# A change to a kernel

A Trainium2 kernel in Tile for eight cores. Each change is traced through the code before it is run; then its result is given, and at the end why.

## The inputs

From the reference program:

~~~python
kernel_name = 'mk_xattn_ffn_d1_seqx_r4_8fc46e'
~~~

The reference program's inputs, by name, type and shape, before any split over the cores:

~~~text
x: bfloat16 [16, 256, 256]
ctx_1024: bfloat16 [16, 256, 256]
L0_xattn_Wq: bfloat16 [256, 256]
L0_xattn_bq: bfloat16 [256]
L0_xattn_Wk: bfloat16 [256, 256]
L0_xattn_bk: bfloat16 [256]
L0_xattn_Wv: bfloat16 [256, 256]
L0_xattn_bv: bfloat16 [256]
L0_xattn_Wo: bfloat16 [256, 256]
L0_xattn_bo: bfloat16 [256]
L0_ffn_router_w: bfloat16 [8, 256]
L0_ffn_router_b: bfloat16 [8]
L0_ffn_expert_w: bfloat16 [8, 256, 256]
L0_ffn_expert_b: bfloat16 [8, 256]
~~~

## The kernel

This version passes the check below. Lines that stand in the diff are not repeated here, as marked.

~~~python
from contextlib import ExitStack
import numpy as np
import ml_dtypes
import concourse.bass as bass
import concourse.tile as tile
from concourse import mybir
from concourse.libnrt import PhysicalAddress
from concourse.replica_groups import get_dma_mask_from_physical, logical_to_physical_core_id
BF = mybir.dt.bfloat16
F32 = mybir.dt.float32
U32 = mybir.dt.uint32
A = mybir.AluOpType
F = mybir.ActivationFunctionType
X = mybir.AxisListType.X
# ... lines 15 to 21 stand in the diff
    ident = np.eye(128, dtype=np.float32)
    perm = ident[:, swap]
    d = e % 16
    inv = 1.0 / 10000.0 ** (2.0 * (d % 8) / 16.0)
    ang = inv[:, None] * np.arange(256)[None, :]
    cos, sin = np.cos(ang), np.sin(ang) * np.where(d < 8, -1.0, 1.0)[:, None]
    par = (e // 16) % 2
    pm = np.stack([par == 0, par == 1], 1).astype(np.float32)
    c0 = np.concatenate([ident, perm], 1).astype(ml_dtypes.bfloat16)
    c1 = np.concatenate([cos, sin], 1).astype(ml_dtypes.bfloat16)
    iota = np.tile(np.arange(8, dtype=np.uint32).view(np.float32), (128, 1))
    c2 = np.concatenate([pm, iota], 1)
    return c0, c1, c2
class Sched:
    LAT = {"T": 0.2, "V": 0.1, "S": 0.1, "P": 0.1, "X": 0.0}
# ... lines 37 to 42 stand in the diff
    def op(self, name, engs, dur, fn, deps, alloc=None, free=None, cls="G", late=False, bonus=0.0):
        alts = [(engs, dur)] if isinstance(engs, str) else engs
        assert name not in self.ops and name not in self.src, name
        self.ops[name] = dict(name=name, alts=alts, fn=fn, deps=deps, alloc=alloc, free=free, cls=cls, late=late, bonus=bonus, idx=len(self.ops))
    def run(self):
        ops, src = self.ops, self.src
        users = {}
        for o in ops.values():
            for d in o["deps"]:
                assert d in ops or d in src, (o["name"], d)
                users.setdefault(d, []).append(o["name"])
        cp = {}
        def path(n):
            if n not in cp:
                a = ops[n]["alts"][0]
                cp[n] = a[1] + self.LAT[a[0]] + max([path(m) for m in users.get(n, [])] + [ops[n]["bonus"]])
            return cp[n]
        for n in ops:
            path(n)
        end, eng_of = dict(src), {}
        free_at = {e: self.avail.get(e, 0.0) for e in "TVSPX"}
        bank_at = {f"{c}{i}": 0.0 for c, k in (("S", 2), ("G", 4)) for i in range(k)}
        held = set()
        todo, order = set(ops), []
        while todo:
            cand = []
            for n in todo:
                o = ops[n]
                if any(d not in end for d in o["deps"]):
                    continue
                best = None
                for e, dur in o["alts"]:
                    t = free_at[e] if e != "X" else 0.0
                    for d in o["deps"]:
                        lat = 0.0 if d in src else (0.06 if e == eng_of[d] == "T" else self.LAT[eng_of[d]] + (0.03 if e == eng_of[d] == "V" else 0.0))
                        t = max(t, end[d] + lat)
                    bk = None
                    if o["alloc"]:
                        fr = [(max(bank_at[k], t), k) for k in bank_at if k[0] in o["cls"] and k not in held]
                        if not fr:
                            continue
                        t, bk = min(fr)
                    if best is None or t + dur < best[1] + best[2]:
                        best = (e, t, dur, bk)
                if best:
                    cand.append((best, n))
            assert cand, ("stuck", sorted(todo)[:10], held)
            tmin = min(c[0][1] for c in cand)
            best, n = max((c for c in cand if c[0][1] <= tmin + 0.12), key=lambda c: (not ops[c[1]]["late"], cp[c[1]], -ops[c[1]]["idx"]))
            e, t, dur, bk = best
            o = ops[n]
            todo.remove(n)
# ... lines 95 to 103 stand in the diff
            if bk:
                held.add(bk)
                self.bank[o["alloc"]] = bk
            if o["free"]:
                k = self.bank[o["free"]]
                held.discard(k)
                bank_at[k] = t + dur + 0.1
            order.append((t, len(order), n, e, dict(self.bank)))
        self.bank_log = order
        full = dict(self.bank)
        self.bank.clear()
        self.bank.update(full)
        for t, _, n, e, _b in sorted(order, key=lambda r: (r[0], r[1])):
            if n is None:
                self.fill(e)
# ... lines 119 to 125 stand in the diff
    c0, c1, c2 = (nc.inline_tensor(t, name=f"ktab{i}") for i, t in enumerate(_tables()))
    x, ctx, out = ins["x"], ins["ctx_1024"], outs[0]
    outv = out[:, :, :].rearrange("(r c) (q p) d -> c q p r d", c=2, p=128)
    with ExitStack() as es:
        cp = es.enter_context(tc.sbuf_pool(name="cst", bufs=1))
        wk = es.enter_context(tc.sbuf_pool(name="wk", bufs=3))
        sm = es.enter_context(tc.sbuf_pool(name="sm", bufs=3))
        pp = es.enter_context(tc.psum_pool(name="pp", bufs=1))
        def w2(name):
            return ins[name][:, :].rearrange("(g p) d -> p g d", p=128)
        def t2(ap):
            return ap.rearrange("(q p) d -> p q d", p=128)
        banks = {f"S{i}": pp.tile([128, 1024], F32, name=f"S{i}") for i in range(2)}
        banks.update({f"G{i}": pp.tile([128, 512], F32, name=f"G{i}") for i in range(4)})
        k0 = cp.tile([128, 2, 128], BF, name="k0")
        tab = cp.tile([128, 2, 256], BF, name="tab")
        kf = cp.tile([128, 10], F32, name="kf")
        xs = [cp.tile([128, 2, 256], BF, name=f"xs{b}") for b in range(2)]
# ... lines 144 to 152 stand in the diff
        EW = cp.tile([128, 8, 2, 256], BF, name="EW")
        recv = cp.tile([128, 4, 8, 256], BF, name="recv")
# ... lines 155 to 161 stand in the diff
        def sel(r, n):
            return ident[:, r : r + 1].to_broadcast([128, n])
        pmask = kf[:, 0:2]
        iotau = kf[:, 2:10].bitcast(U32)
        es.enter_context(tc.manual_schedule())
        SP = nc.sync
        SP.dma_start(out=xs[0][:], in_=t2(x[0]))
        S.dma_start(out=k0[:], in_=c0[:, :].rearrange("p (a b) -> p a b", a=2))
        V.memset(wz[:], 0.0)
        SP.dma_start(out=cs[0][:], in_=t2(ctx[0]))
        P.dma_start(out=wraw["k"][:], in_=w2("L0_xattn_Wk"))
        V.memset(ball[:], 0.0)
        V.memset(bal2[:], 0.0)
        V.memset(mh[:], -0.5)
        SP.dma_start(out=wraw["q"][:], in_=w2("L0_xattn_Wq"))
        S.dma_start(out=ball[BK : BK + 1, :], in_=ins["L0_xattn_bk"][:].unsqueeze(0))
        P.dma_start(out=ball[BQ : BQ + 1, :], in_=ins["L0_xattn_bq"][:].unsqueeze(0))
        SP.dma_start(out=tab[:], in_=c1[:, :].rearrange("p (a b) -> p a b", a=2))
        SP.dma_start(out=kf[:], in_=c2[:, :])
        SP.dma_start(out=wraw["v"][:], in_=w2("L0_xattn_Wv"))
        SP.dma_start(out=bal2[BV : BV + 1, :], in_=ins["L0_xattn_bv"][:].unsqueeze(0))
# ... lines 183 to 201 stand in the diff
            elif eng == "S":
# ... lines 203 to 208 stand in the diff
        B = sch.bank
        def fb(name):
            return banks[B[name]][:, 0:512]
        def hb(name):
# ... lines 213 to 219 stand in the diff
        kr = [sb(f"kr{b}") for b in range(2)]
        qT = [sb(f"qr{b}") for b in range(2)]
        kz = [sb(f"kz{b}", (128, 2, 2, 256)) for b in range(2)]
        vT = sb("vT")
        stx = [cp.tile([128, 6], F32, name=f"st{u}") for u in range(4)]
        mvx = [cp.tile([128, 8], F32, name=f"mv{u}") for u in range(4)]
        ys = [cp.tile([128, 256], BF, name=f"y{u}") for u in range(4)]
        VS512 = [("V", 0.33), ("S", 0.48)]
# ... lines 228 to 241 stand in the diff
                for k in range(2):
                    for dc in range(2):
                        T.transpose(tv[:, dc, k, :], src[:, k, dc * 128 : dc * 128 + 128], ident)
            op(name + ".t", "T", 0.26, pe, deps + ["k0"], alloc=name)
            op(name, VS512, 0, lambda e: cpy(e, dst[:, :, 0:256], hb(name)[:, 0:512].rearrange("p (c q) -> p c q", c=2)), [name + ".t"], free=name)
        def xprep(b, eng):
            for q in range(2):
                u = 2 * b + q
                m = mvx[u]
                def stats(e, u=u, q=q):
                    V.bn_stats(stx[u][:], xs[b][:, q, :])
                def aggr(e, u=u, m=m):
                    V.bn_aggr(m[:, 0:2], stx[u][:])
                def rstd(e, m=m):
                    P.tensor_scalar(m[:, 2:3], m[:, 1:2], 1e-5, None, A.add)
                    P.tensor_tensor(m[:, 3:4], m[:, 2:3], mh[:, 0:1], A.pow)
                def norm(e, m=m, q=q):
                    if e == "V":
                        V.tensor_scalar(xh[b][:, q, :], xs[b][:, q, :], m[:, 0:1], m[:, 3:4], A.subtract, A.mult)
                    else:
                        P.tensor_scalar(xh[b][:, q, :], xs[b][:, q, :], m[:, 5:6], m[:, 3:4], A.add, A.mult)
                def neg(e, m=m):
                    P.tensor_scalar(m[:, 5:6], m[:, 0:1], -1.0, None, A.mult)
                op(f"bn{u}", "V", 0.34, stats, [f"x{b}"])
                op(f"ag{u}", "V", 0.08, aggr, [f"bn{u}"])
                op(f"rs{u}", "P", 0.8, rstd, [f"ag{u}"])
                if eng == "P":
                    op(f"ng{u}", "P", 0.18, neg, [f"ag{u}"])
# ... lines 270 to 298 stand in the diff
                else:
                    P.tensor_scalar(kz[b][:, g, par, :], kr[b][:, g, :], pmask[:, par : par + 1], 1.0, A.mult, A.mult)
            for par in range(2):
# ... lines 302 to 321 stand in the diff
                return fb(name).rearrange("p (k e) -> p k e", k=2)
            def pe(e):
                pv = view()
                for k in range(2):
                    for dc in range(2):
                        T.matmul(pv[:, k, :], lhsT=ctxT[b][:, dc, k * 128 : k * 128 + 128], rhs=vT[:, dc, :], start=dc == 0, stop=False)
                    T.matmul(pv[:, k, :], lhsT=sel(BV, 128), rhs=bal2[:], start=False, stop=True)
            op(name + ".p", "T", 0.75, pe, ["WvT", f"cT{b}", "bv"], alloc=name)
            op(name, [("V", 0.6), ("S", 0.48)], 0, lambda e: cpy(e, vx[b][:, :, :, 0:16], view().rearrange("p k (h d) -> p k h d", d=16)), [name + ".p"], free=name)
        rm = cp.tile([8, 2], F32, name="rm")
        rc = cp.tile([8, 256], BF, name="rc")
        rcT = cp.tile([128, 2, 8], BF, name="rcT")
        boT = cp.tile([128, 2], BF, name="boT")
        woX = cp.tile([128, 2, 264], BF, name="woX")
        cb = cp.tile([128, 16], F32, name="cb")
        t0 = cp.tile([128, 4, 8], F32, name="t0")
        def router():
            op("r0", "V", 0.34, lambda e: V.tensor_reduce(rm[:, 0:1], rw[:], X, A.add), ["rw"])
            op("r1", "V", 0.07, lambda e: V.tensor_scalar(rm[:, 1:2], rm[:, 0:1], 1.0 / 256.0, None, A.mult), ["r0"])
            op("r2", "V", 0.2, lambda e: V.tensor_scalar(rc[:], rw[:], rm[:, 1:2], None, A.subtract), ["r1"])
            def pe1(e):
                t = hb("RT")
                for dc in range(2):
                    T.transpose(t[:, 256 + dc * 8 : 264 + dc * 8], rc[:, dc * 128 : dc * 128 + 128], ident[0:8, 0:8])
                    T.transpose(t[:, dc * 128 : dc * 128 + 128], bal2[:, dc * 128 : dc * 128 + 128], ident)
            op("r3", "T", 0.4, pe1, ["r2", "bo", "bv", "k0"], alloc="RT")
            op("r4", "V", 0.08, lambda e: V.tensor_copy(rcT[:].rearrange("p c e -> p (c e)"), hb("RT")[:, 256:272]), ["r3"])
            op("r5", "V", 0.08, lambda e: V.tensor_copy(boT[:], hb("RT")[:, 0:256].rearrange("p (c e) -> p c e", c=2)[:, :, BO]), ["r3", "r4"], free="RT")
            def pe2(e):
                ps = fb("RP")
                for dc in range(2):
                    for oc in range(2):
                        T.matmul(ps[:, dc * 8 : dc * 8 + 8], lhsT=wraw["o"][:, oc, dc * 128 : dc * 128 + 128], rhs=rcT[:, oc, :], start=oc == 0, stop=oc == 1)
                for oc in range(2):
                    T.matmul(ps[:, 16:24], lhsT=boT[:, oc : oc + 1].to_broadcast([128, 128]), rhs=rcT[:, oc, :], start=oc == 0, stop=oc == 1)
                T.matmul(ps[:, 24:32], lhsT=sel(BR, 128), rhs=bal2[:, 0:8], start=True, stop=True)
                for u in range(4):
                    b, q = divmod(u, 2)
                    o = 32 + u * 8
                    for dc in range(2):
                        T.matmul(ps[:, o : o + 8], lhsT=xhT[b][:, dc, q * 128 : q * 128 + 128], rhs=rcT[:, dc, :], start=dc == 0, stop=dc == 1)
            op("r6", "T", 0.4, pe2, ["r5", "wo", "xT0", "xT1"], alloc="RP")
            op("r7", "V", 0.08, lambda e: V.tensor_copy(woX[:, :, 256:264], fb("RP")[:, 0:16].rearrange("p (c e) -> p c e", c=2)), ["r6"])
            op("r8", "V", 0.08, lambda e: V.tensor_copy(cb[:], fb("RP")[:, 16:32]), ["r6"])
            def tz(e):
                for u in range(4):
                    o = 32 + u * 8
                    V.scalar_tensor_tensor(t0[:, u, :], fb("RP")[:, o : o + 8], mvx[u][:, 4:5], cb[:, 0:8], A.mult, A.add)
            op("r9", "V", 0.6, tz, ["r7", "r8", "sd0", "sd1", "sd2", "sd3"], free="RP")
        pts = [cp.tile([128, 2, 2, 2, 128], BF, name=f"pt{i}") for i in range(4)]
        def step(n):
            u, s = divmod(n, 4)
            b, qc = divmod(u, 2)
            g, jp = divmod(s, 2)
            pt = pts[n % 4]
            def scv():
                return banks[B[f"sc{n}"]][:].rearrange("p (r a k q) -> p r a k q", r=2, a=2, k=2)
            def score(e):
                sc = scv()
                for par in range(2):
                    for kc in range(2):
                        for rt in range(2):
                            j = 2 * jp + rt
                            T.matmul(
                                sc[:, rt, par, kc, :],
                                lhsT=kz[b][32 * j : 32 * j + 32, g, par, kc * 128 : kc * 128 + 128],
                                rhs=qT[b][32 * j : 32 * j + 32, g, qc * 128 : qc * 128 + 128],
                                start=True, stop=True, tile_position=(32 * j, 0),
                            )
            def pv(e):
                o_ps = fb(f"o{u}")[:, 0:272].rearrange("p (h d) -> p h d", d=17)
                for rt in range(2):
                    for par in range(2):
                        h = 8 * g + 2 * (2 * jp + rt) + par
                        for kc in range(2):
                            T.matmul(o_ps[:, h, :], lhsT=pt[:, rt, par, kc, :], rhs=vx[b][:, kc, h, :], start=kc == 0, stop=kc == 1)
            op(f"sc{n}", "T", 0.38, score, [f"kz{b}{g}0", f"kz{b}{g}1", f"Q{u}"] + ([f"sc{n - 1}"] if n else []), alloc=f"sc{n}", cls="S")
            op(f"ex{n}", "S", 0.91, lambda e: S.activation(pt[:], scv(), F.Exp, scale=0.25), [f"sc{n}"] + ([f"pv{n - 4}"] if n >= 4 else []), free=f"sc{n}")
            op(f"pv{n}", "T", 0.30, pv, [f"ex{n}", f"V{b}"] + ([f"pv{n - 1}"] if n else []), alloc=f"o{u}" if s == 0 else None)
        def tail(u, last=False):
            b, qc = divmod(u, 2)
            cls = "GS" if last else "G"
            f = lambda name, w, dt=F32: cp.tile([128, w], dt, name=f"{name}{u}")
            rec, s6, mv, rs, lg = f("rec", 16), f("s6", 6), f("mw", 4), f("rz", 2), f("lg", 8)
            mx, ix, sw, oh, mr, ex = f("mx", 8), f("ix", 8, U32), f("sw", 6), f("oh", 8), f("mr", 8), f("ex", 8)
            on, x2, xg = f("on", 256, BF), f("x2", 256), cp.tile([128, 4, 256], BF, name=f"xg{u}")
            oT, mT, xT = cp.tile([128, 2, 128], BF, name=f"oT{u}"), f("mT", 128, BF), cp.tile([128, 4, 2, 128], BF, name=f"xgT{u}")
            N = lambda s: f"{s}_{u}"
            ov = lambda: fb(f"o{u}")[:, 0:272].rearrange("p (h d) -> p h d", d=17)
            pw = lambda: fb(N("w"))
            op(N("rec"), "V", 0.17, lambda e: V.reciprocal(rec[:], ov()[:, :, 16]), [f"pv{4 * u + 3}"])
            op(N("on"), "V", 0.34, lambda e: V.tensor_tensor(on[:].rearrange("p (h d) -> p h d", d=16), ov()[:, :, 0:16], rec[:].unsqueeze(2).to_broadcast([128, 16, 16]), A.mult), [N("rec")], free=f"o{u}")
            def t_o(e):
                for dc in range(2):
                    T.transpose(hb(N("w"))[:, 528 + dc * 128 : 656 + dc * 128], on[:, dc * 128 : dc * 128 + 128], ident)
            op(N("oTt"), "T", 0.15, t_o, [N("on")], alloc=N("w"), cls=cls)
            op(N("oT"), VS256, 0, lambda e: cpy(e, oT[:].rearrange("p c e -> p (c e)"), hb(N("w"))[:, 528:784]), [N("oTt")])
            def wo(e):
                ps = pw()
                T.matmul(ps[:, 0:256], lhsT=sel(BO, 128), rhs=bal2[:], start=True, stop=False)
                T.matmul(ps[:, 0:256], lhsT=ident, rhs=xs[b][:, qc, :], start=False, stop=False)
                for dc in range(2):
                    T.matmul(ps[:, 0:256], lhsT=oT[:, dc, :], rhs=woX[:, dc, 0:256], start=False, stop=dc == 1)
                for dc in range(2):
                    T.matmul(ps[:, 256:264], lhsT=oT[:, dc, :], rhs=woX[:, dc, 256:264], start=dc == 0, stop=dc == 1)
            op(N("wo"), "T", 0.55, wo, [N("oT"), "WoT", "r9"])
# ... lines 428 to 463 stand in the diff
                    T.transpose(hb(N("c"))[:, i : i + 128], xg[:, g, dc * 128 : dc * 128 + 128], ident)
            for g in range(4):
                op(N(f"xt{g}"), "T", 0.13, lambda e, g=g: xt(e, g), [N(f"xg{g}")] + ([N("xt0")] if g else []), alloc=N("c") if g == 0 else None, cls=cls)
            xf = xT[:].rearrange("p g c q -> p (g c q)")
            if last:
                for h in range(2):
                    op(N(f"xe{h}"), VS512, 0, lambda e, h=h: cpy(e, xf[:, 512 * h : 512 * h + 512], hb(N("c"))[:, 512 * h : 512 * h + 512]), [N(f"xt{g}") for g in range(4)] + ([N("xe0")] if h else []), free=N("c") if h else None)
                xe = [N("xe0"), N("xe0"), N("xe1"), N("xe1")]
            else:
# ... lines 473 to 491 stand in the diff
        sch.avail["P"] = 2.2
# ... lines 493 to 515 stand in the diff
            )
        op("bc", "P", 0.3, bcast, ["ewT"])
        op("bcw", "X", 4.5, lambda e: None, ["bc"])
        op("EW", "T", 0.1, lambda e: cc.wait_inc(cc.sems[4], 16, acquire=[EW[:]]), ["bcw"])
# ... lines 520 to 529 stand in the diff
            step(n)
        for u in range(4):
# ... lines 532 to 557 stand in the diff
~~~

## The check

Each version is built for the chip and then run in the instruction-level simulator with its race detector on. The run must end, and the outputs must be finite and agree with the reference within bounds. A version can fail by a data race, a semaphore race, a deadlock, NaN or inf, wrong values, a read of memory that it has not written, or a refusal by the build. The simulator fills memory that was never written with NaN and refuses most reads of bytes that still belong to an earlier tile. Tile gives a tile its slot at its first write; tiles of one tag take their slots in the order in which the code first writes them, while other ready work may be reordered; a deadlock over slots is found when the kernel is built. The race detector takes semaphore waits and drains, with what follows from them, as order. Queue order serves between TensorE's matmuls and transposes, except in the row-tile case below; on another engine it does not order a compute instruction's write after an earlier compute instruction's read, whatever the distance. It also counts as data races, when nothing orders them, two engines on one PSUM bank and 32-partition quadrant, reads included; two matmuls from different row tiles of one tiling mode into one bank and quadrant; and two Pool instructions in which different Q7 cores both read or both write the same 16 partitions, the cores being counted from each operand's start partition. A wait on an engine's compute instruction covers its earlier compute instructions. Most reads of SBUF or PSUM bytes last written under another tensor's name are refused, padding included.

## Change 1, to the kernel above

~~~diff
--- before.py
+++ after.py
@@ -15,7 +15,7 @@
 ET = mybir.EngineType
 def input_shard_spec():
     s = (("core_a", "core_b", "hbm"), None, None)
-    return {"x": s, "ctx_1024": s, "L0_ffn_expert_w": s}
+    return {"x": s, "ctx_1024": s, "L0_ffn_expert_w": s, "L0_ffn_expert_b": (s[0], None)}
 def _tables():
     e = np.arange(128)
     swap = (e // 16) * 16 + (e % 16 + 8) % 16
@@ -37,6 +37,7 @@
     def __init__(self):
         self.ops, self.bank = {}, {}
         self.src = {}
+        self.nfill = self.nmiss = 0
         self.avail = {}
     def source(self, name, t):
         self.src[name] = t
@@ -95,9 +96,11 @@
             if e == "T" and self.fill:
                 g = free_at["T"]
                 spare = [k for k in bank_at if k not in held and k != bk and bank_at[k] <= g]
-                while t - g > 0.3 and spare:
+                while t - g > 0.2 and spare:
                     order.append((g, len(order), None, spare[-1], None))
-                    g += 0.23
+                    self.nfill += 1
+                    g += 0.25
+                self.nmiss += t - g > 0.2
             if e != "X":
                 free_at[e] = t + dur
             end[n], eng_of[n] = t + dur, e
@@ -119,7 +122,7 @@
             else:
                 ops[n]["fn"](e)
         self.length = max(end.values())
-        print("PRED", self.length)
+        print("PRED", self.length, self.nfill, self.nmiss)
 def kernel(tc, ins, outs):
     nc = tc.nc
     V, S, P, T = nc.vector, nc.scalar, nc.gpsimd, nc.tensor
@@ -144,9 +147,8 @@
         cs = [cp.tile([128, 2, 256], BF, name=f"cs{b}") for b in range(2)]
         wraw = {n: cp.tile([128, 2, 256], BF, name=f"w{n}") for n in "qkvo"}
         ball = cp.tile([128, 256], BF, name="ball")
-        ballr = cp.tile([128, 256], BF, name="ballr")
         bal2 = cp.tile([128, 256], BF, name="bal2")
-        eb = cp.tile([128, 512], BF, name="eb")
+        ebc = cp.tile([128, 2], BF, name="ebc")
         rw = cp.tile([8, 256], BF, name="rw")
         ew = cp.tile([128, 2, 256], BF, name="ew")
         ewT = cp.tile([128, 2, 256], BF, name="ewT")
@@ -155,7 +157,6 @@
         mh = cp.tile([128, 2], F32, name="mh")
         wz = cp.tile([128, 512], BF, name="wz")
         vx = [cp.tile([128, 2, 16, 17], BF, name=f"vx{b}") for b in range(2)]
-        mbs = [cp.tile([128, 128], BF, name=f"mb{u}") for u in range(4)]
         ident, perm = k0[:, 0, :], k0[:, 1, :]
         BQ, BK = range(2)
         BV, BO, BR = range(3)
@@ -183,19 +184,12 @@
         SP.dma_start(out=cs[1][:], in_=t2(ctx[1]))
         SP.dma_start(out=xs[1][:], in_=t2(x[1]))
         SP.dma_start(out=ew[:], in_=ins["L0_ffn_expert_w"][0].rearrange("(c p) d -> p c d", p=128))
+        SP.dma_start(out=ebc[:], in_=ins["L0_ffn_expert_b"][0].rearrange("(c p) -> p c", p=128))
         SP.dma_start(out=bal2[BO : BO + 1, :], in_=ins["L0_xattn_bo"][:].unsqueeze(0))
         SP.dma_start(out=bal2[BR : BR + 1, 0:8], in_=ins["L0_ffn_router_b"][:].unsqueeze(0))
         SP.dma_start(out=rw[:], in_=ins["L0_ffn_router_w"][:, :])
         SP.dma_start(out=wraw["o"][:], in_=w2("L0_xattn_Wo"))
         cc = es.enter_context(tc.collective(replica_groups=[list(range(8))], shared_outs=[recv[:], EW[:]], sems=5))
-        def late_setup():
-            P.memset(eb[:], 0.0)
-            SP.dma_start(
-                out=eb[0:4, :].rearrange("g (j o) -> g j o", j=2),
-                in_=ins["L0_ffn_expert_b"][:, :].rearrange("(j g) o -> g j o", j=2),
-            )
-            for u in range(4):
-                P.memset(mbs[u][:], 0.0)
         def cpy(eng, o, i):
             if eng == "V":
                 V.tensor_copy(o, i)
@@ -203,6 +197,32 @@
                 S.activation(o, i, F.Copy)
             else:
                 P.tensor_copy(o, i)
+        def gather(units, final):
+            for arm in tc.SwitchCoreId([ET.Pool, ET.SP] if final else [ET.Pool], n=128):
+                node = arm.pa.node_id
+                rank = arm.logical % 8
+                base = arm.logical - rank
+                dst = logical_to_physical_core_id(base, node)
+                to = PhysicalAddress.from_phys(dst, node_id=node)
+                if rank:
+                    mask = get_dma_mask_from_physical(arm.pa.phys, dst)
+                    for u in units:
+                        cc.remote_dma(recv[:, u, rank, :], ys[u][:], remote_sem=cc.sems[u], pid=to.pnc, routing_id=to.rid, dma_engine_mask=mask)
+                elif not final:
+                    cc.wait_entry_barrier(synchronizes=[recv[:]])
+                else:
+                    total = 0
+                    for r in range(1, 8):
+                        src = logical_to_physical_core_id(base + r, node)
+                        total += bin(get_dma_mask_from_physical(src, dst)).count("1")
+                    cc.wait_entry_barrier(synchronizes=[recv[:]])
+                    for u in (0, 1, 2, "o", 3):
+                        if u == "o":
+                            for v in range(4):
+                                SP.dma_start(out=outv[v // 2, v % 2][:, 0, :], in_=ys[v][:])
+                            continue
+                        cc.wait_inc(cc.sems[u], total, acquire=[recv[:, u]])
+                        SP.dma_start(out=outv[u // 2, u % 2][:, 1:8, :], in_=recv[:, u, 1:8, :])
         sch = Sched()
         sch.fill = lambda k: T.matmul(banks[k][:, 0:512], lhsT=wz[:, 0:128], rhs=wz[:], start=True, stop=True)
         op = sch.op
@@ -213,7 +233,8 @@
             return banks[B[name]][:, 0:512].bitcast(BF)
         def sb(name, shape=(128, 2, 256)):
             return cp.tile(list(shape), BF, name=name)
-        wT = {n: sb(f"{n}T", (128, 2, 2, 2, 128)) for n in "qk"}
+        wT = {n: sb(f"{n}T") for n in "qk"}
+        bcol = cp.tile([128, 2, 2], F32, name="bcol")
         ctxT = [sb(f"cT{b}") for b in range(2)]
         xhT = [sb(f"xT{b}") for b in range(2)]
         xh = [sb(f"xh{b}") for b in range(2)]
@@ -228,14 +249,12 @@
         VS256 = [("V", 0.20), ("S", 0.27)]
         for n, t in dict(x0=2.4, k0=2.9, c0=3.2, wk=3.6, bqk=3.7, wq=4.0, tab=4.4, kf=4.45, wv=5.05, bv=5.1, c1=5.85, x1=6.25, ew=6.65, bo=7.0, rw=7.4, wo=8.1).items():
             sch.source(n, t)
-        def w_T(n, g):
+        def bias_cols():
             def pe(e):
-                tv = hb(f"W{n}{g}")[:, 0:512].rearrange("p (s c e) -> p s c e", s=2, c=2)
-                for s, m in enumerate((ident, perm)):
-                    for dc in range(2):
-                        T.transpose(tv[:, s, dc, :], wraw[n][:, g, dc * 128 : dc * 128 + 128], m)
-            op(f"W{n}{g}.t", "T", 0.26, pe, [f"w{n}", "k0"], alloc=f"W{n}{g}")
-            op(f"W{n}{g}", VS512, 0, lambda e: cpy(e, wT[n][:, g].rearrange("p s c e -> p (s c e)"), hb(f"W{n}{g}")[:, 0:512]), [f"W{n}{g}.t"], free=f"W{n}{g}")
+                for dc in range(2):
+                    T.transpose(hb("bcol")[:, dc * 128 : dc * 128 + 128], ball[:, dc * 128 : dc * 128 + 128], ident)
+            op("bcol.t", "T", 0.13, pe, ["bqk", "k0"], alloc="bcol")
+            op("bcol", "V", 0.08, lambda e: V.tensor_copy(bcol[:], hb("bcol")[:, 0:256].rearrange("p (c r) -> p c r", c=2)[:, :, 0:2]), ["bcol.t"], free="bcol")
         def tr4(name, src, dst, deps):
             def pe(e):
                 tv = hb(name)[:, 0:512].rearrange("p (c k q) -> p c k q", c=2, k=2)
@@ -270,29 +289,31 @@
                 op(f"xh{u}", eng, 0.26 if eng == "V" else 0.53, norm, [f"rs{u}"] + ([f"ng{u}"] if eng == "P" else []))
                 op(f"sd{u}", "P", 0.14, lambda e, m=m: P.tensor_tensor(m[:, 4:5], m[:, 2:3], m[:, 3:4], A.mult), [f"rs{u}"])
             tr4(f"xT{b}", xh[b], xhT[b], [f"xh{2 * b}", f"xh{2 * b + 1}"])
-        def rope(name, src, tb, res, evac, add, four, deps, outs_):
-            v = (lambda t: t[:].rearrange("p g (s c) -> p g s c", s=2)) if four else (lambda t: t[:])
-            pick = (lambda t, s: v(t)[:, :, s, :]) if four else (lambda t, s: v(t)[:, s, :])
-            tmp = sb(name + "tm")
-            if evac == "S":
-                raw = sb(name + "rw")
-                op(name + ".e", "S", 0.48, lambda e: S.activation(v(raw), src(), F.Copy), deps, free=name)
-                op(name + ".m", "V", 0.34, lambda e: V.tensor_tensor(v(tmp), v(raw), tb, A.mult), [name + ".e", "tab"])
-            else:
-                op(name + ".m", "V", 0.60, lambda e: V.tensor_tensor(v(tmp), src(), tb, A.mult), deps + ["tab"], free=name)
-            alts = [("V", 0.2), ("P", 0.62)] if add == "VP" else add
-            op(name, alts, 0.2, lambda e: (V if e == "V" else P).tensor_tensor(res, pick(tmp, 0), pick(tmp, 1), A.add), [name + ".m"])
+        def rope(name, cls, src, nblk, bsel, cosb, sinb, res, evac, add, mm, deps):
+            w = 256 // nblk
+            raw, tm1, tm2 = (cp.tile([128, nblk, w], BF, name=f"{name}{x}") for x in "rcs")
+            view = lambda k: fb(name)[:, k * 256 : k * 256 + 256].rearrange("p (n w) -> p n w", n=nblk)
+            op(name + ".p", "T", 0.12 * 2 * (1 if nblk == 1 else 1.1), lambda e: mm(view(0)), deps, alloc=name, cls=cls)
+            def ev(e):
+                for i in range(nblk):
+                    bp = bcol[:, bsel[i][0], bsel[i][1] : bsel[i][1] + 1]
+                    if e == "S":
+                        S.activation(raw[:, i, :], view(0)[:, i, :], F.Identity, bias=bp)
+                    else:
+                        V.tensor_scalar(raw[:, i, :], view(0)[:, i, :], bp, None, A.add)
+            op(name + ".e", evac, 0.3, ev, [name + ".p", "bcol"])
+            op(name + ".r", "T", 0.13, lambda e: T.matmul(fb(name)[:, 256:512], lhsT=perm, rhs=raw[:].rearrange("p n w -> p (n w)"), start=True, stop=True), [name + ".e", "k0"])
+            op(name + ".c", [("V", 0.2), ("P", 0.62)] if add == "VP" else [("P", 0.62)] if add == "P" else [("V", 0.2)], 0,
+               lambda e: (V if e == "V" else P).tensor_tensor(tm1[:], raw[:], cosb, A.mult), [name + ".e", "tab"])
+            op(name + ".s", "V", 0.34, lambda e: V.tensor_tensor(tm2[:], view(1), sinb, A.mult), [name + ".r", "tab"], free=name)
+            op(name, [("V", 0.2), ("P", 0.62)] if add == "VP" else [("P", 0.62)] if add == "P" else [("V", 0.2)], 0,
+               lambda e: (V if e == "V" else P).tensor_tensor(res, tm1[:], tm2[:], A.add), [name + ".c", name + ".s"])
         def k_all(b, g, evac, add, mask, cls="G"):
             name = f"K{b}{g}"
-            def pe(e):
-                ps = fb(name).rearrange("p (s q) -> p s q", s=2)
-                for s in range(2):
-                    for dc in range(2):
-                        T.matmul(ps[:, s, :], lhsT=wT["k"][:, g, s, dc, :], rhs=ctxT[b][:, dc, :], start=dc == 0, stop=False)
-                    bl = ball if s == 0 else ballr
-                    T.matmul(ps[:, s, :], lhsT=bl[:, g * 128 : g * 128 + 128], rhs=sel(BK, 256), start=False, stop=True)
-            op(name + ".p", "T", 0.75, pe, [f"Wk{g}", f"cT{b}", "blr"], alloc=name, cls=cls)
-            rope(name, lambda: fb(name).rearrange("p (s q) -> p s q", s=2), tab[:], kr[b][:, g, :], evac, add, False, [name + ".p"], None)
+            def mm(ps):
+                for dc in range(2):
+                    T.matmul(ps[:, 0, :], lhsT=wT["k"][:, dc, g * 128 : g * 128 + 128], rhs=ctxT[b][:, dc, :], start=dc == 0, stop=dc == 1)
+            rope(name, cls, None, 1, [(g, BK)], tab[:, 0:1, :], tab[:, 1:2, :], kr[b][:, g : g + 1, :], evac, add, mm, ["Wk", f"cT{b}"])
             def km(e, par):
                 if e == "V":
                     V.tensor_scalar(kz[b][:, g, par, :], kr[b][:, g, :], pmask[:, par : par + 1], None, A.mult)
@@ -302,20 +323,13 @@
                 op(f"kz{b}{g}{par}", mask, 0.2, lambda e, par=par: km(e, par), [name, "kf"])
         def q_all(u, evac, add, cls="G"):
             b, q = divmod(u, 2)
-            name = f"Q{u}"
-            def view():
-                return fb(name).rearrange("p (g s q) -> p g s q", g=2, s=2)
-            def pe(e):
-                ps = view()
+            sl = slice(q * 128, q * 128 + 128)
+            def mm(ps):
                 for g in range(2):
-                    for s in range(2):
-                        for dc in range(2):
-                            T.matmul(ps[:, g, s, :], lhsT=wT["q"][:, g, s, dc, :], rhs=xhT[b][:, dc, q * 128 : q * 128 + 128], start=dc == 0, stop=False)
-                        bl = ball if s == 0 else ballr
-                        T.matmul(ps[:, g, s, :], lhsT=bl[:, g * 128 : g * 128 + 128], rhs=sel(BQ, 128), start=False, stop=True)
-            op(name + ".p", "T", 0.75, pe, ["Wq0", "Wq1", f"xT{b}", "blr"], alloc=name, cls=cls)
-            tb = tab[:, :, q * 128 : q * 128 + 128].unsqueeze(1).to_broadcast([128, 2, 2, 128])
-            rope(name, view, tb, qT[b][:, :, q * 128 : q * 128 + 128], evac, add, True, [name + ".p"], None)
+                    for dc in range(2):
+                        T.matmul(ps[:, g, :], lhsT=wT["q"][:, dc, g * 128 : g * 128 + 128], rhs=xhT[b][:, dc, sl], start=dc == 0, stop=dc == 1)
+            cosb, sinb = (tab[:, i : i + 1, sl].to_broadcast([128, 2, 128]) for i in range(2))
+            rope(f"Q{u}", cls, None, 2, [(0, BQ), (1, BQ)], cosb, sinb, qT[b][:, :, sl], evac, add, mm, ["Wq", f"xT{b}"])
         def v_all(b):
             name = f"V{b}"
             def view():
@@ -428,36 +442,35 @@
             op(N("bn"), "V", 0.34, lambda e: V.bn_stats(s6[:], pw()[:, 0:256]), [N("wo")])
             op(N("x2"), "S", 0.27, lambda e: S.activation(x2[:], pw()[:, 0:256], F.Copy), [N("wo"), N("bn")])
             op(N("ag"), "V", 0.08, lambda e: V.bn_aggr(mv[:, 0:2], s6[:]), [N("bn")])
-            op(N("lg"), "V", 0.08, lambda e: V.tensor_tensor(lg[:], pw()[:, 256:264], t0[:, u, :], A.add), [N("wo"), N("bn")])
-            op(N("nm"), "V", 0.07, lambda e: V.tensor_scalar(mv[:, 2:3], mv[:, 0:1], -1.0, None, A.mult), [N("ag")])
+            op(N("lg"), "V", 0.08, lambda e: V.tensor_tensor(lg[:], pw()[:, 256:264], t0[:, u, :], A.add), [N("wo"), N("bn"), N("x2")], free=N("w"))
             def rstd(e):
                 P.tensor_scalar(rs[:, 1:2], mv[:, 1:2], 1e-5, None, A.add)
                 P.tensor_tensor(rs[:, 0:1], rs[:, 1:2], mh[:, 0:1], A.pow)
+            def shift(e):
+                P.tensor_tensor(mv[:, 2:3], rs[:, 1:2], rs[:, 0:1], A.mult)
+                P.tensor_tensor(mv[:, 3:4], mv[:, 2:3], mv[:, 0:1], A.subtract)
             op(N("rs"), "P", 0.8, rstd, [N("ag")])
+            op(N("nm"), "P", 0.35, shift, [N("rs")])
             op(N("lz"), "V", 0.14, lambda e: V.scalar_tensor_tensor(lg[:], lg[:], rs[:, 0:1], cb[:, 8:16], A.mult, A.add), [N("lg"), N("rs"), "r8"])
             op(N("mx"), "V", 0.33, lambda e: V.max_with_indices(mx[:], ix[:], lg[:]), [N("lz")])
-            op(N("oh"), "V", 0.08, lambda e: V.tensor_tensor(oh[:], iotau, ix[:, 0:1].to_broadcast([128, 8]), A.is_equal), [N("mx"), "kf"])
+            op(N("mk"), "V", 0.08, lambda e: V.scalar_tensor_tensor(oh[:, 0:4], ix[:, 0:1].to_broadcast([128, 4]), 3, iotau[:, 0:4], A.bitwise_and, A.is_equal), [N("mx"), "kf"])
             op(N("nx"), "V", 0.07, lambda e: V.tensor_scalar(sw[:, 0:1], mx[:, 0:1], -1.0, None, A.mult), [N("mx")])
-            op(N("mk"), "V", 0.07, lambda e: V.tensor_tensor(oh[:, 0:4], oh[:, 0:4], oh[:, 4:8], A.add), [N("oh")])
             op(N("mr"), "V", 0.13, lambda e: V.tensor_scalar(mr[:, 0:4], oh[:, 0:4], rs[:, 0:1], None, A.mult), [N("mk")])
-            op(N("mn"), "V", 0.13, lambda e: V.tensor_scalar(mr[:, 4:8], mr[:, 0:4], mv[:, 2:3], None, A.mult), [N("mr"), N("nm")])
-            op(N("mb"), "P", 0.13, lambda e: P.tensor_copy(mbs[u][:, 0:4], oh[:, 0:4]), [N("mk"), "late"])
+            op(N("mn"), "V", 0.13, lambda e: V.tensor_scalar(mr[:, 4:8], mr[:, 0:4], mv[:, 3:4], None, A.mult), [N("mr"), N("nm")])
             def xgf(e, g):
                 o, i = xg[:, g, :], x2[:]
                 if e == "V":
-                    V.tensor_scalar(o, i, mv[:, 0:1], mr[:, g : g + 1], A.subtract, A.mult)
+                    V.tensor_scalar(o, i, mv[:, 3:4], mr[:, g : g + 1], A.add, A.mult)
                 elif e == "S":
                     S.activation(o, i, F.Identity, bias=mr[:, 4 + g : 5 + g], scale=mr[:, g : g + 1])
                 else:
-                    P.tensor_scalar(o, i, mv[:, 2:3], mr[:, g : g + 1], A.add, A.mult)
+                    P.tensor_scalar(o, i, mv[:, 3:4], mr[:, g : g + 1], A.add, A.mult)
             for g in range(4):
                 op(N(f"xg{g}"), [("P", 0.53), ("V", 0.33), ("S", 0.49)], 0, lambda e, g=g: xgf(e, g), [N("x2"), N("mr"), N("mn")])
             op(N("ex"), "S", 0.29, lambda e: S.activation(ex[:], lg[:], F.Exp, bias=sw[:, 0:1], accum_out=sw[:, 2:3]), [N("nx")])
             op(N("sr"), "V", 0.08, lambda e: V.reciprocal(sw[:, 3:4], sw[:, 2:3]), [N("ex")])
             op(N("a1"), "V", 0.07, lambda e: V.scalar_tensor_tensor(sw[:, 5:6], ix[:, 0:1], 4.0, sw[:, 3:4], A.is_ge, A.mult), [N("sr")])
             op(N("a0"), "V", 0.07, lambda e: V.tensor_tensor(sw[:, 4:5], sw[:, 3:4], sw[:, 5:6], A.subtract), [N("a1")])
-            op(N("mTt"), "T", 0.07, lambda e: T.transpose(hb(N("w"))[:, 784:912], mbs[u][:], ident), [N("mb")])
-            op(N("mT"), [("V", 0.13), ("S", 0.17)], 0, lambda e: cpy(e, mT[:], hb(N("w"))[:, 784:912]), [N("mTt"), N("lg"), N("x2")], free=N("w"))
             def xt(e, g):
                 for dc in range(2):
                     i = (2 * g + dc) * 128
@@ -473,19 +486,27 @@
                 op(N("xe"), [("V", 0.6), ("S", 0.9)], 0, lambda e: cpy(e, xf, hb(N("c"))), [N(f"xt{g}") for g in range(4)], free=N("c"))
                 xe = [N("xe")] * 4
             ew4 = EW[:].rearrange("p (j g) c o -> p g c j o", j=2)
-            op(N("ym"), "T", 0.23, lambda e: T.matmul(fb(N("y")), lhsT=mT[:], rhs=eb[:], start=True, stop=False), [N("mT"), "eb"], alloc=N("y"), cls=cls)
-            def ymm(e, g):
-                for dc in range(2):
-                    T.matmul(fb(N("y")), lhsT=xT[:, g, dc, :], rhs=ew4[:, g, dc], start=False, stop=g == 3 and dc == 1)
-            for g in range(4):
-                op(N(f"y{g}"), "T", 0.46, lambda e, g=g: ymm(e, g), [xe[g], N(f"y{g - 1}") if g else N("ym"), "EW"])
-            op(N("z0"), "V", 0.4, lambda e: V.scalar_tensor_tensor(x2[:], fb(N("y"))[:, 0:256], sw[:, 4:5], x2[:], A.mult, A.add), [N("y3"), N("a0")] + [N(f"xg{g}") for g in range(4)])
-            op(N("z1"), "V", 0.4, lambda e: V.scalar_tensor_tensor(ys[u][:], fb(N("y"))[:, 256:512], sw[:, 5:6], x2[:], A.mult, A.add), [N("z0")], free=N("y"), bonus=4.0 * (3 - u))
-        bv4 = ball[:].rearrange("p (h s e) -> p h s e", s=2, e=8)
-        br4 = ballr[:].rearrange("p (h s e) -> p h s e", s=2, e=8)
-        def blr(e):
-            for s in range(2):
-                P.tensor_copy(br4[:, :, s, :], bv4[:, :, 1 - s, :])
+            def ymm(e, g, j):
+                for dc in range(2):
+                    T.matmul(fb(N("y"))[:, j], lhsT=xT[:, g, dc, :], rhs=ew4[:, g, dc], start=g == 0 and dc == 0, stop=g == 3 and dc == 1)
+            def ymj(e, g, j):
+                for dc in range(2):
+                    T.matmul(fb(N(f"y{j}_"))[:, 0:256], lhsT=xT[:, g, dc, :], rhs=ew4[:, g, dc, j, :], start=g == 0 and dc == 0, stop=g == 3 and dc == 1)
+            xgs = [N(f"xg{g}") for g in range(4)]
+            if last:
+                for j in range(2):
+                    for g in range(4):
+                        d = N(f"y{j}_{g - 1}") if g else (N("y0_3") if j else N("a0"))
+                        op(N(f"y{j}_{g}"), "T", 0.25, lambda e, g=g, j=j: ymj(e, g, j), [xe[g], d, "EW"], alloc=N(f"y{j}_") if g == 0 else None, cls=cls)
+                y0, y1 = (lambda: fb(N("y0_"))[:, 0:256]), (lambda: fb(N("y1_"))[:, 0:256])
+                d0, d1, f0, f1 = N("y0_3"), N("y1_3"), N("y0_"), N("y1_")
+            else:
+                for g in range(4):
+                    op(N(f"y{g}"), "T", 0.5, lambda e, g=g: ymm(e, g, slice(0, 512)), [xe[g], "EW"] + ([N(f"y{g - 1}")] if g else []), alloc=N("y") if g == 0 else None, cls=cls)
+                y0, y1 = (lambda: fb(N("y"))[:, 0:256]), (lambda: fb(N("y"))[:, 256:512])
+                d0, d1, f0, f1 = N("y3"), N("y3"), None, N("y")
+            op(N("z0"), "V", 0.4, lambda e: V.scalar_tensor_tensor(x2[:], y0(), sw[:, 4:5], x2[:], A.mult, A.add), [d0, N("a0")] + xgs, free=f0)
+            op(N("z1"), "V", 0.4, lambda e: V.scalar_tensor_tensor(ys[u][:], y1(), sw[:, 5:6], x2[:], A.mult, A.add), [N("z0"), d1], free=f1, bonus=4.0 * (3 - u))
         def ones(e):
             for b in range(2):
                 P.memset(vx[b][:, :, :, 16:17], 1.0)
@@ -493,23 +514,34 @@
         sch.avail["S"] = 3.0
         sch.avail["V"] = 0.9
         sch.avail["T"] = 3.0
-        op("blr", "P", 0.46, blr, ["bqk"])
         op("ones", "P", 0.3, ones, [], late=True)
-        op("late", "P", 1.1, lambda e: late_setup(), [], late=True)
-        op("eb", "X", 2.0, lambda e: None, ["late"])
-        for g in range(2):
-            w_T("k", g)
+        EV = [("S", 0.3), ("V", 0.34)]
+        EV2 = [("S", 0.42), ("V", 0.44)]
         tr4("cT0", cs[0], ctxT[0], ["c0"])
+        tr4("Wk", wraw["k"], wT["k"], ["wk"])
+        bias_cols()
         xprep(0, "V")
-        for g in range(2):
-            w_T("q", g)
-        k_all(0, 0, "V", "V", [("V", 0.2), ("P", 0.45)], cls="S")
-        q_all(0, "S", "V", cls="S")
-        k_all(0, 1, "V", "V", [("V", 0.2), ("P", 0.45)])
+        tr4("Wq", wraw["q"], wT["q"], ["wq"])
+        k_all(0, 0, EV, "V", [("V", 0.2), ("P", 0.45)], cls="S")
+        q_all(0, EV2, "V", cls="S")
+        k_all(0, 1, EV, "V", [("V", 0.2), ("P", 0.45)])
         tr4("WvT", wraw["v"], vT, ["wv"])
         v_all(0)
-        q_all(1, "S", "V")
-        tr4("ewT", ew, ewT, ["ew"])
+        q_all(1, EV2, "VP")
+        ews = cp.tile([128, 2], F32, name="ews")
+        ewc = cp.tile([128, 2], F32, name="ewc")
+        ew2 = sb("ew2")
+        op("es", "V", 0.6, lambda e: V.tensor_reduce(ews[:], ew[:], X, A.add), ["ew"])
+        op("ed", "V", 0.07, lambda e: V.tensor_tensor(ewc[:], ebc[:], ews[:], A.subtract), ["es"])
+        op("ec", "V", 0.07, lambda e: V.tensor_scalar(ewc[:], ewc[:], 1.0 / 256.0, None, A.mult), ["ed"])
+        def ewadd(e, c):
+            if e == "V":
+                V.tensor_scalar(ew2[:, c, :], ew[:, c, :], ewc[:, c : c + 1], None, A.add)
+            else:
+                P.tensor_scalar(ew2[:, c, :], ew[:, c, :], ewc[:, c : c + 1], 1.0, A.add, A.mult)
+        for c in range(2):
+            op(f"ew2{c}", [("V", 0.2), ("P", 0.5)], 0, lambda e, c=c: ewadd(e, c), ["ec"])
+        tr4("ewT", ew2, ewT, ["ew20", "ew21"])
         def bcast(e):
             cc.remote_dma_broadcast_einops(
                 EW[:].rearrange("p r c o -> p r (c o)"), ewT[:].rearrange("p c o -> p (c o)"), remote_sem=cc.sems[4], repeat="R p f -> S p R f"
@@ -520,10 +552,10 @@
         tr4("cT1", cs[1], ctxT[1], ["c1"])
         xprep(1, "P")
         for g in range(2):
-            k_all(1, g, "V", "P", [("P", 0.45)])
+            k_all(1, g, EV, "VP", [("V", 0.2), ("P", 0.45)])
         v_all(1)
-        q_all(2, "S", "VP")
-        q_all(3, "S", "VP")
+        q_all(2, EV2, "VP")
+        q_all(3, EV2, "VP")
         router()
         tr4("WoT", wraw["o"], woX, ["wo"])
         for n in range(16):
@@ -532,26 +564,6 @@
             tail(u, u == 3)
         for _ in range(6):
             T.matmul(banks["G3"][:], lhsT=wz[:, 0:128], rhs=wz[:], start=True, stop=True)
+        op("snd", "P", 1.2, lambda e: gather((0, 1), False), ["z1_0", "z1_1"], late=True)
         sch.run()
-        for us in ((0, 1, 2, 3),):
-            for arm in tc.SwitchCoreId([ET.Pool, ET.SP], n=128):
-                node = arm.pa.node_id
-                rank = arm.logical % 8
-                base = arm.logical - rank
-                dst = logical_to_physical_core_id(base, node)
-                to = PhysicalAddress.from_phys(dst, node_id=node)
-                if rank:
-                    mask = get_dma_mask_from_physical(arm.pa.phys, dst)
-                    for u in us:
-                        cc.remote_dma(recv[:, u, rank, :], ys[u][:], remote_sem=cc.sems[u], pid=to.pnc, routing_id=to.rid, dma_engine_mask=mask)
-                else:
-                    total = 0
-                    for r in range(1, 8):
-                        src = logical_to_physical_core_id(base + r, node)
-                        total += bin(get_dma_mask_from_physical(src, dst)).count("1")
-                    cc.wait_entry_barrier(synchronizes=[recv[:]])
-                    for u in us:
-                        nc.sync.dma_start(out=outv[u // 2, u % 2][:, 0, :], in_=ys[u][:])
-                    for u in us:
-                        cc.wait_inc(cc.sems[u], total, acquire=[recv[:, u]])
-                        nc.sync.dma_start(out=outv[u // 2, u % 2][:, 1:8, :], in_=recv[:, u, 1:8, :])
+        gather((2, 3), True)
~~~

### Trace

1. The diff, hunk by hunk.
 - Shard spec: `L0_ffn_expert_b` becomes sharded on dim 0.
 - Sched: counters, the fill threshold and the fill step.
 - Tiles: `ballr`, `eb` and `mbs` go; `ebc` [128,2] BF comes.
 - DMA: one SP load into `ebc`; `late_setup` goes.
 - `gather(units, final)` replaces the closing loop: `recv`, `ys`, `cc.sems[0..3]`, `outv`.
 - `wT` becomes [128,2,256]; `bcol` F32 [128,2,2] is new; `bias_cols` replaces `w_T`.
 - `rope`, `k_all`, `q_all`: the rotation becomes a matmul with `perm` into columns 256:512 of the same bank.
 - `tail`: mask, shift, earlier free of `w`, no `ym`; unit 3 uses two y banks.
 - Setup: `ews`, `ewc`, `ew2`; `snd` on Pool.

2. Sched. Does a filler matmul strike a live bank? `spare` excludes held banks, the new `bk`, and banks with `bank_at[k] > g`. Fills and allocating matmuls share the TensorE queue, and Tile tracks the bank's readers. A step of 0.25 can overrun `t` by little, which changes timing only.

3. Removed names. `blr`, `late`, `eb` and `mb` were dependencies of K, Q, `eb`, `mb`, `mTt` and `ym`, all rewritten or removed in the diff. `mT` is still allocated in an unchanged line and never touched. A tile without a write takes no slot.

4. Weights. `tr4("Wk", wraw["k"], ...)` transposes `src[:, k, dc*128:...]` to `tv[:, dc, k, :]`. So `wT["k"][:, dc, g*128:+128]` is input chunk dc by output block g, and that is the `lhsT` slice read. The shape fits `dst[:, :, 0:256]`.

5. Bias columns. `ball` is zeroed over all 128 rows, and rows BQ=0 and BK=1 are loaded. After the transpose, column r of chunk c is bias row r, and `[:, :, 0:2]` copies both. `bcol[:, g, BK]` for K and `bcol[:, i, BQ]` for Q match. The bf16 transposes have unit step and even length, which the Trainium skill's PSUM page allows.

6. `rope` and accumulation. For Q0: g=0 runs dc=0 (start), dc=1 (stop) on columns 0:128, then g=1 on 128:256. Does the second start harm the first? The PSUM page says `first_mm` clears bits and not data, and g=0 has finished. `.r` then starts on 256:512 after `.e` has copied 0:256 to `raw`. No group is open.

7. Bank conflict in `rope`? `.e` reads the bank on V or S after `.p`; `.r` depends on `.e`; `.s` reads after `.r` and frees. `.c` reads only SBUF, so Pool may run it. `perm` is a symmetric swap matrix, so `lhsT=perm` rotates correctly, and sin carries the sign. The bias enters before the rotation and so is rotated too, as `ballr` did. Shapes are K [128,1,256] and Q [128,2,128], with cos broadcast over the two blocks.

8. Expert bias. With xn normalised, its sum over d is 0. `ewc = (b - sum W)/256` is added to every W element, and xg becomes mask·(xn + 1). The product is W·xn + sum W + 256·ewc = W·xn + b. Is xg really xn+1? `shift` gives `mv[2] = (var+eps)·rstd = std` and `mv[3] = std - mean`; `(x2 + mv[3])·mask·rstd` is xn + 1. The S form uses `mr[4+g] = mr[g]·mv[3]`, the same value. Rounding W' to bf16 adds an error of the usual size.

9. `ebc` layout: `"(c p) -> p c"` gives output c*128+p, matching `ew` and `ews`. Index [0] takes the single sharded row. The load has a strided last dim, which the DMA page calls one descriptor per element: slow, and 256 in all, far below 65,535. `ew2` is fully written per c before `tr4("ewT", ew2, ...)`.

10. Mask line: `ix` broadcast, `bitwise_and` 3, then `is_equal` with `iotau[:, 0:4]`, output F32. Expert 6 gives 6&3=2, group 2, and `ew4`'s `(j g)` has g = index mod 4. The meaning is right. Is mixing a bitwise op with a comparison legal? The Trainium skill's VectorE operand page describes raw-bit mode, where a scalar is a raw pattern and bits pass unconverted. It does not say whether a comparison may follow in that mode. This stays open, as a possible refusal or wrong mask.

11. `tail` bank `w`: after the removal of `mT` the readers are `bn`, `x2`, `lg`. `lg` depends on `wo`, `bn` and `x2`, so freeing there is the last use. V and S reads of one bank are ordered by `x2` needing `bn` and `lg` needing `x2`.

12. y. Units 0 to 2: start at g=0, dc=0, stop at g=3, dc=1, over 512 columns. Unit 3: `y0_` and `y1_` are separate allocations, so `z0` reading `y0_` on V does not meet TensorE writing `y1_`. Names such as `y0_3_3` do not collide with `y3_0`. `z0` overwrites `x2` after all `xg`, through `xgs`.

13. Gather. `snd` depends on `z1_0` and `z1_1`; nonzero ranks send `ys[0]` and `ys[1]` on Pool with sems 0 and 1; the final call sends 2 and 3. Each sem still receives the same seven contributions and `total` is computed as before, so no count mixes. Rank 0 meets the entry barrier in the first switch and again in the last. Could the second hang? All cores have entered by then; the body of `wait_entry_barrier` is not printed, so no failure follows. `ys` is not written after its send. SP output loads of `ys` come after `z1` by Tile's tracking, and each `recv[:, u]` is read after its `wait_inc`.

14. Pool order: could `snd` block something it needs? It waits for V's `z1_1`; the sorted issue places its producers earlier, so no cycle forms.

15. Weighing. Arithmetic, banks and semaphores close. The riskiest new access is `.r` writing columns 256:512 of a bank that `.e` just read, closed by `[name + ".e", "k0"]`. Open remain the bitwise-and plus compare instruction and, less so, the repeated barrier. The forecast is a pass, with a build refusal over the mask instruction as the next likeliest end.

Verdict before the run: it passes the check (chance of passing: 67 in 100).

### Result

The version was refused by the build.

~~~text
AssertionError: scalar_tensor_tensor: op0=bitwise_and and op1=is_equal pair a bitwise op with an arithmetic op; both must be bitwise or both arithmetic (bypass pairs with either)
~~~

## Trying a fix

Step 10 left this open as a possible refusal. In the message, `op0=bitwise_and` and `op1=is_equal` are the two operators of the `mk` line, which the change rewrote. The group mask needs arithmetic operators only: compare eight expert columns, then add the halves.

~~~diff
--- before.py
+++ after.py
@@ -454,5 +454,6 @@
             op(N("lz"), "V", 0.14, lambda e: V.scalar_tensor_tensor(lg[:], lg[:], rs[:, 0:1], cb[:, 8:16], A.mult, A.add), [N("lg"), N("rs"), "r8"])
             op(N("mx"), "V", 0.33, lambda e: V.max_with_indices(mx[:], ix[:], lg[:]), [N("lz")])
-            op(N("mk"), "V", 0.08, lambda e: V.scalar_tensor_tensor(oh[:, 0:4], ix[:, 0:1].to_broadcast([128, 4]), 3, iotau[:, 0:4], A.bitwise_and, A.is_equal), [N("mx"), "kf"])
+            op(N("oh"), "V", 0.08, lambda e: V.tensor_tensor(oh[:], iotau, ix[:, 0:1].to_broadcast([128, 8]), A.is_equal), [N("mx"), "kf"])
+            op(N("mk"), "V", 0.07, lambda e: V.tensor_tensor(oh[:, 0:4], oh[:, 0:4], oh[:, 4:8], A.add), [N("oh")])
             op(N("nx"), "V", 0.07, lambda e: V.tensor_scalar(sw[:, 0:1], mx[:, 0:1], -1.0, None, A.mult), [N("mx")])
             op(N("mr"), "V", 0.13, lambda e: V.tensor_scalar(mr[:, 0:4], oh[:, 0:4], rs[:, 0:1], None, A.mult), [N("mk")])
~~~

Expert 6 sets column 6 of `oh`, and the add moves it to column 2, so the mask is the one intended. Both instructions stood in the passing kernel, `oh` is still eight columns wide, and `mr` still waits for `mk`. The remaining risk lies in parts the refusal hid: the later y banks, the early `snd` switch on Pool and the second `wait_entry_barrier` on rank 0. A pass is more likely than not. Chance of passing: 70 in 100.

The patched version passed the check.

The run confirms that the `mk` instruction was the only one refused and that the rest of the change passes with the patch; nothing ran on a chip. The patch cures the fault and gives up the one-instruction mask, restoring two Vector instructions per unit.

## Why change 1 failed

The rule is the message's own: the two operators of one `scalar_tensor_tensor` must be of one kind, bitwise or arithmetic, and bypass may stand beside either. A comparison counts as arithmetic. The kernel before the change never met the rule here, because it compared in one `tensor_tensor` and folded the halves in another, each with a single operator.

On a chip. The build refuses this version, so no program exists and nothing reaches a chip.

The trace in hindsight. Step 10 quoted the right line, asked "Is mixing a bitwise op with a comparison legal?" and left it open. Step 15 then forecast a pass, with a refusal there as the next likeliest end. The place was found, the verdict was not.

The forecast of a pass could hold only if a comparison could follow inside raw-bit mode. The Trainium skill's page on scalar operands and raw-bit mode says that streams and scalars pass unconverted in that mode, while an integer scalar is otherwise converted to fp32 on load. The instruction asked for an unconverted AND and a numeric comparison writing an F32 mask in one pass. That conflict was a ground for leaning to refusal.

The index arithmetic of step 10 holds. Step 11's list of the readers of bank `w` leaves out `oT`, which copies `hb(N("w"))[:, 528:784]`; `wo` depends on `oT`, so the free at `lg` still comes at the last use. Step 13 raised a doubt about a hang at the second barrier; the patch does not touch it, and the patched version passed.

To carry over. When an edit fuses two Vector ops into one `scalar_tensor_tensor`, check that op0 and op1 are both bitwise or both arithmetic, `is_equal` counting as arithmetic and bypass pairing with either.
